# A change to a kernel

A Trainium2 kernel in Tile for eight cores. Each change is traced through the code before it is run; then its result is given, and at the end why.

## The inputs

From the reference program:

~~~python
kernel_name = 'mk_adaln_d1_jaxref_r4_e0b12a'
_drawn_inputs = setup_float32
def setup_float32(seed: int=0):
    np.random.seed(seed)
    _w = jnp.asarray
    def _L0_attn_setup():
        import jax, jax.numpy as jnp
        import numpy as np
        key = jax.random.key(0)
        k1, k2, k3 = jax.random.split(key, 3)
        N, S, D = (8, 512, 256)
        x = jax.random.normal(k1, (N, S, D), dtype=jnp.float32)
        std = np.sqrt(2.0 / D).astype(np.float32)
        w_lhs = jax.random.normal(k2, (1, 1, D), dtype=jnp.float32) * std
        w_rhs = jax.random.normal(k3, (1, 1, D), dtype=jnp.float32) * std
        return {'x': x, 'w_lhs': w_lhs, 'w_rhs': w_rhs}
    _L0_attn_in = _L0_attn_setup()
    def _L0_ffn_setup():
        import jax, jax.numpy as jnp
        import numpy as np
        HIDDEN = 256
        INTER = 1024
        key = jax.random.key(0)
        k1, k2, k3, k4, k5 = jax.random.split(key, 5)
        hidden_states = jax.random.normal(k1, (4, 512, HIDDEN), dtype=jnp.float32)
        W1 = jax.random.normal(k2, (HIDDEN, INTER), dtype=jnp.float32) * (1.0 / np.sqrt(HIDDEN))
        b1 = jax.random.normal(k3, (INTER,), dtype=jnp.float32) * 0.02
        W2 = jax.random.normal(k4, (INTER, HIDDEN), dtype=jnp.float32) * (1.0 / np.sqrt(INTER))
        b2 = jax.random.normal(k5, (HIDDEN,), dtype=jnp.float32) * 0.02
        return {'hidden_states': hidden_states, 'W1': W1, 'b1': b1, 'W2': W2, 'b2': b2}
    _L0_ffn_in = _L0_ffn_setup()
    _L0_c = _w((lambda *s: np.random.randn(*s).astype(np.float32) * 0.05)(8, 256))
    _L0_wmod = _w((lambda *s: np.random.randn(*s).astype(np.float32) * 0.05)(256, 6 * 256) * 256 ** (-0.5))
    _d = {'L0_attn_x': _L0_attn_in['x'], 'L0_attn_w_lhs': _L0_attn_in['w_lhs'], 'L0_attn_w_rhs': _L0_attn_in['w_rhs'], 'L0_ffn_W1': _L0_ffn_in['W1'], 'L0_ffn_b1': _L0_ffn_in['b1'], 'L0_ffn_W2': _L0_ffn_in['W2'], 'L0_ffn_b2': _L0_ffn_in['b2'], 'L0_c': _L0_c, 'L0_wmod': _L0_wmod}
    _x0 = _d['L0_attn_x']
    _d['L0_attn_x'] = jax.random.normal(jax.random.fold_in(jax.random.key(0), 1), (8, 1024, 256), dtype=_x0.dtype)
    del _x0
    return _d
def setup_float32(seed=0):
    import zlib
    import numpy as np
    out = dict(_drawn_inputs(seed))
    spreads = {}
    factors = {'L0_attn_w_lhs': 8.0, 'L0_attn_w_rhs': 8.0, 'L0_ffn_b1': 8.0, 'L0_ffn_b2': 8.0}
    for name, (base, spread) in spreads.items():
        noise = np.random.default_rng([zlib.crc32(name.encode()), seed]).standard_normal(out[name].shape)
        drawn = base * np.exp(spread * noise) if base else spread * noise
        out[name] = jnp.asarray(drawn.astype(out[name].dtype))
    for name, factor in factors.items():
        out[name] = (out[name] * factor).astype(out[name].dtype)
    return out
def setup_inputs():
    return {k: jnp.asarray(v).astype(jnp.bfloat16) for k, v in setup_float32(0).items()}
~~~

## The kernel

This version passes the check below.

~~~python
from concourse import mybir
from concourse.libnrt import PhysicalAddress, logical_to_physical_core_id, get_dma_mask_from_physical
from concourse.masks import make_identity
ET = mybir.EngineType
ALU = mybir.AluOpType
ACT = mybir.ActivationFunctionType
AX = mybir.AxisListType
BF = mybir.dt.bfloat16
F32 = mybir.dt.float32
def input_shard_spec():
    return {"L0_attn_x": (("core_a", "core_b", "hbm"), None, None),
            "L0_c": (("core_a", "core_b", "hbm"), None)}
def gather_to_rank0(tc, cc, srcs, slots, ov):
    nc = tc.nc
    for arm in tc.SwitchCoreId(engines=[ET.Pool, ET.SP], n=256):
        base = arm.logical - arm.logical % 8
        r = arm.logical % 8
        node = arm.pa.node_id
        root = PhysicalAddress.from_phys(logical_to_physical_core_id(base, node), node)
        if r == 0:
            cc.wait_entry_barrier(synchronizes=[])
            total = 0
            for q in range(1, 8):
                total += bin(get_dma_mask_from_physical(logical_to_physical_core_id(base + q, node), root.phys)).count("1")
            for j in range(len(srcs)):
                nc.sync.dma_start(out=ov[:, 0, j, :], in_=srcs[j][:])
                cc.wait_inc(cc.sems[j], total, acquire=[slots[j][:]])
                nc.sync.dma_start(out=ov[:, 1:8, j, :], in_=slots[j][:, 1:8, :])
        else:
            mask = get_dma_mask_from_physical(arm.pa.phys, root.phys)
            for j in range(len(srcs)):
                cc.remote_dma(slots[j][:, r, :], srcs[j][:], remote_sem=cc.sems[j],
                              pid=root.pnc, routing_id=root.rid, dma_engine_mask=mask)
def kernel(tc, ins, outs):
    nc = tc.nc
    x, out = ins["L0_attn_x"], outs[0]
    NB = 8
    CEXP = 20.0
    ov = out[:, :, :].rearrange("r (p j) d -> p r j d", j=NB)
    xv = x[0, :, :].rearrange("(p j) d -> p j d", j=NB)
    with tc.sbuf_pool(name="const", bufs=1) as cp, \
            tc.sbuf_pool(name="work", bufs=2) as wp, \
            tc.psum_pool(name="psA", bufs=4) as psA, \
            tc.psum_pool(name="psV", bufs=2) as psV, \
            tc.psum_pool(name="psT", bufs=2) as psT:
        slots = [cp.tile([128, 8, 256], BF, name=f"ev{j}") for j in range(NB)]
        res = [cp.tile([128, 256], BF, name=f"res{j}") for j in range(NB)]
        with tc.collective(replica_groups=[list(range(8))], shared_outs=[e[:] for e in slots], sems=NB) as cc:
            with tc.manual_schedule(engines={ET.PE, ET.Activation, ET.DVE, ET.Pool, ET.SP}):
                cT = cp.tile([128, 2], BF, name="cT")
                wlr = cp.tile([128, 2, 2], BF, name="wlr")
                nc.scalar.dma_start(out=cT[:], in_=ins["L0_c"][0, :].rearrange("(k p) -> p k", p=128))
                nc.scalar.preload_act_table_set("natural_log_exp_and_others")
                xa = [cp.tile([128, 4, 256], BF, name=f"xa{h}") for h in range(2)]
                wm = [cp.tile([128, 2, 512], BF, name=f"wm{h}") for h in range(3)]
                wmv = ins["L0_wmod"][:, :].rearrange("(k p) n -> p k n", p=128)
                w1 = cp.tile([128, 2, 1024], BF, name="w1")
                w2 = cp.tile([128, 8, 256], BF, name="w2")
                b1 = cp.tile([128, 8], BF, name="b1")
                b2r = cp.tile([1, 256], BF, name="b2r")
                nc.sync.dma_start(out=xa[0][:], in_=xv[:, 0:4, :])
                nc.sync.dma_start(out=wlr[:, 0, :], in_=ins["L0_attn_w_lhs"][0, 0, :].rearrange("(k p) -> p k", p=128))
                nc.sync.dma_start(out=wlr[:, 1, :], in_=ins["L0_attn_w_rhs"][0, 0, :].rearrange("(k p) -> p k", p=128))
                nc.sync.dma_start(out=wm[0][:], in_=wmv[:, :, 0:512])
                nc.sync.dma_start(out=xa[1][:], in_=xv[:, 4:8, :])
                nc.sync.dma_start(out=wm[1][:], in_=wmv[:, :, 512:1024])
                nc.sync.dma_start(out=wm[2][:], in_=wmv[:, :, 1024:1536])
                nc.sync.dma_start(out=b2r[:], in_=ins["L0_ffn_b2"][:].rearrange("(o d) -> o d", o=1))
                nc.sync.dma_start(out=w2[:], in_=ins["L0_ffn_W2"][:, :].rearrange("(k p) n -> p k n", p=128))
                nc.sync.dma_start(out=w1[:], in_=ins["L0_ffn_W1"][:, :].rearrange("(k p) n -> p k n", p=128))
                nc.sync.dma_start(out=b1[:], in_=ins["L0_ffn_b1"][:].rearrange("(k p) -> p k", p=128))
                zero = cp.tile([128, 512], BF, name="zero")
                nc.vector.memset(zero[:], 0.0)
                ident = cp.tile([128, 128], BF, name="ident")
                make_identity(nc, ident[:])
                eps = cp.tile([128, 1], F32, name="eps")
                nc.vector.memset(eps[:], 1e-5)
                one = cp.tile([128, 1], F32, name="one")
                nc.vector.memset(one[:], 1.0)
                nC = cp.tile([128, 1], F32, name="nC")
                nc.vector.memset(nC[:], -CEXP)
                ones = cp.tile([1, 128], BF, name="ones")
                nc.gpsimd.memset(ones[:], 1.0)
                vv = [cp.tile([128, 257], BF, name=f"v{i}") for i in range(NB)]
                for i in range(NB):
                    nc.gpsimd.memset(vv[i][:, 256:257], 0.5)
                pw = psA.tile([128, 512], F32, name="pw", tag="a")
                for n in range(11):
                    nc.tensor.matmul(pw[:], lhsT=zero[:, 0:128], rhs=zero[:], start=True, stop=True)
                st = cp.tile([128, 8, 6], F32, name="st")
                mv = cp.tile([128, 8, 2], F32, name="mv")
                rs = [cp.tile([128, 2], F32, name=f"rs{q}") for q in range(4)]
                xn = [cp.tile([128, 256], BF, name=f"xn{i}") for i in range(NB)]
                def stats(*blocks):
                    for i in blocks:
                        nc.vector.bn_stats(out=st[:, i, :], in_=xa[i // 4][:, i % 4, :])
                    for i in blocks:
                        nc.vector.bn_aggr(out=mv[:, i, :], in_=st[:, i, :])
                def normalise(i):
                    nc.vector.tensor_scalar(out=xn[i][:], in0=xa[i // 4][:, i % 4, :], scalar1=mv[:, i, 0:1],
                                            scalar2=rs[i // 2][:, i % 2:i % 2 + 1], op0=ALU.subtract, op1=ALU.mult)
                def rstd(q):
                    nc.scalar.activation(out=rs[q][:], in_=mv[:, 2 * q:2 * q + 2, 1], func=ACT.Ln, bias=eps[:])
                    nc.scalar.activation(out=rs[q][:], in_=rs[q][:], func=ACT.Exp, scale=-0.5)
                u = cp.tile([128, 2], F32, name="u")
                ua = cp.tile([128, 2], F32, name="ua")
                sgn = cp.tile([128, 2], F32, name="sgn")
                th = cp.tile([128, 2], F32, name="th")
                sc = cp.tile([128, 2], BF, name="sc")
                scb = cp.tile([128, 2, 128], BF, name="scb")
                nc.gpsimd.tensor_scalar(out=th[:], in0=cT[:], scalar1=-80.0, scalar2=None, op0=ALU.max)
                nc.scalar.activation(out=th[:], in_=th[:], func=ACT.Exp, scale=-1.0)
                nc.scalar.activation(out=th[:], in_=th[:], func=ACT.Ln, bias=one[:])
                nc.scalar.activation(out=th[:], in_=th[:], func=ACT.Exp, scale=-1.0)
                nc.gpsimd.tensor_tensor(out=u[:], in0=wlr[:, 0, :], in1=wlr[:, 1, :], op=ALU.mult)
                nc.gpsimd.tensor_scalar(out=sgn[:], in0=u[:], scalar1=0.0, scalar2=2.0, op0=ALU.is_ge, op1=ALU.mult)
                nc.gpsimd.tensor_tensor(out=sc[:], in0=th[:], in1=cT[:], op=ALU.mult)
                nc.gpsimd.tensor_scalar(out=sgn[:], in0=sgn[:], scalar1=1.0, scalar2=None, op0=ALU.subtract)
                nc.gpsimd.tensor_tensor(out=ua[:], in0=u[:], in1=sgn[:], op=ALU.mult)
                nc.gpsimd.tensor_scalar(out=ua[:], in0=ua[:], scalar1=1e-37, scalar2=None, op0=ALU.max)
                for k in range(2):
                    nc.gpsimd.tensor_copy(out=scb[:, k, :], in_=sc[:, k:k + 1].to_broadcast([128, 128]))
                modT = cp.tile([128, 4, 2], F32, name="modT")
                def columns(half):
                    base = half * 3
                    pm = psV.tile([128, 4], F32, name=f"pm{half}", tag="v")
                    for v in range(2):
                        for h in range(2):
                            col = v * 2 + h
                            off = (base + v) * 256 + h * 128
                            for k in range(2):
                                nc.tensor.matmul(pm[:, col:col + 1], lhsT=wm[off // 512][:, k, off % 512:off % 512 + 128],
                                                 rhs=sc[:, k:k + 1], start=(k == 0), stop=(k == 1))
                    return pm
                stats(0, 1)
                rstd(0)
                stats(2, 3)
                rstd(1)
                nc.scalar.activation(out=ua[:], in_=ua[:], func=ACT.Ln)
                nc.scalar.activation(out=ua[:], in_=ua[:], func=ACT.Exp, scale=0.5)
                pm = columns(0)
                normalise(0)
                normalise(1)
                normalise(2)
                normalise(3)
                nc.vector.tensor_tensor(out=modT[:, 0, :], in0=pm[:, 0:2], in1=ua[:], op=ALU.mult)
                nc.vector.scalar_tensor_tensor(out=modT[:, 1, :], in0=pm[:, 2:4], scalar=1.0, in1=ua[:], op0=ALU.add, op1=ALU.mult)
                aT = [cp.tile([128, 2, 512], BF, name=f"aT{h}") for h in range(2)]
                bT = [cp.tile([128, 2, 512], BF, name=f"bT{h}") for h in range(2)]
                def transposes(h):
                    pts = [psT.tile([128, 512], BF, name=f"ptx{h}{k}", tag="t") for k in range(2)]
                    for j in range(4):
                        for k in range(2):
                            nc.tensor.transpose(pts[k][:, j * 128:(j + 1) * 128], xn[h * 4 + j][:, k * 128:(k + 1) * 128], ident[:])
                    nc.scalar.activation(out=aT[h][:, 0, :], in_=pts[0][:], func=ACT.Identity, bias=modT[:, 0, 0:1], scale=modT[:, 1, 0:1])
                    nc.vector.tensor_scalar(out=aT[h][:, 1, :], in0=pts[1][:], scalar1=modT[:, 1, 1:2], scalar2=modT[:, 0, 1:2],
                                            op0=ALU.mult, op1=ALU.add)
                    for k in (1, 0):
                        nc.vector.tensor_scalar(out=bT[h][:, k, :], in0=aT[h][:, k, :], scalar1=sgn[:, k:k + 1], scalar2=None, op0=ALU.mult)
                P = [cp.tile([128, 1024], BF, name=f"P{i}") for i in range(NB)]
                def scores(i, n):
                    ps = psA.tile([128, 512], F32, name=f"S{i}{n}", tag="a")
                    for k in (1, 0):
                        nc.tensor.matmul(ps[:], lhsT=bT[i // 4][:, k, (i % 4) * 128:(i % 4 + 1) * 128],
                                         rhs=aT[n][:, k, :], start=(k == 1), stop=(k == 0))
                    nc.scalar.activation(out=P[i][:, n * 512:(n + 1) * 512], in_=ps[:], func=ACT.Exp, bias=nC[:], scale=1.0)
                transposes(0)
                stats(4, 5)
                scores(0, 0)
                rstd(2)
                stats(6, 7)
                rstd(3)
                scores(1, 0)
                for i in (4, 5, 6, 7):
                    normalise(i)
                scores(2, 0)
                scores(3, 0)
                prs = []
                def row(h):
                    pr = psV.tile([128, 512], F32, name=f"pr{h}", tag="v")
                    for k in range(2):
                        nc.tensor.matmul(pr[:], lhsT=scb[:, k, :], rhs=wm[h][:, k, :], start=(k == 0), stop=(k == 1))
                    prs.append(pr)
                row(0)
                row(1)
                transposes(1)
                def gate(src, name):
                    mag = cp.tile([128, 256], F32, name=name + "m")
                    nc.vector.tensor_scalar(out=mag[:], in0=src, scalar1=-1.0, scalar2=None, op0=ALU.mult)
                    sg_ = cp.tile([128, 256], F32, name=name + "s")
                    nc.vector.tensor_scalar(out=sg_[:], in0=src, scalar1=0.0, scalar2=0.5, op0=ALU.is_ge, op1=ALU.subtract)
                    nc.vector.tensor_tensor(out=mag[:], in0=mag[:], in1=src, op=ALU.max)
                    g = cp.tile([128, 256], F32, name=name)
                    nc.vector.scalar_tensor_tensor(out=g[:], in0=mag[:], scalar=0.25, in1=sg_[:], op0=ALU.max, op1=ALU.mult)
                    return g
                for i in range(3):
                    scores(i, 1)
                ga = gate(prs[1][:, 0:256], "ga")
                gs = cp.tile([128, 256], F32, name="gs")
                nc.vector.scalar_tensor_tensor(out=gs[:], in0=prs[0][:, 0:256], scalar=2.0, in1=ga[:], op0=ALU.mult, op1=ALU.mult)
                g1 = cp.tile([128, 256], BF, name="g1")
                nc.vector.scalar_tensor_tensor(out=g1[:], in0=prs[0][:, 256:512], scalar=1.0, in1=ga[:], op0=ALU.add, op1=ALU.mult)
                for i in range(NB):
                    nc.vector.tensor_tensor(out=vv[i][:, 0:256], in0=xn[i][:], in1=g1[:], op=ALU.mult)
                xg = []
                for i in range(NB):
                    t = cp.tile([128, 256], F32, name=f"xg{i}")
                    nc.gpsimd.tensor_tensor(out=t[:], in0=xa[i // 4][:, i % 4, :], in1=gs[:], op=ALU.add)
                    xg.append(t)
                scores(3, 1)
                for i in range(4, 6):
                    scores(i, 0)
                    scores(i, 1)
                row(2)
                pm = columns(1)
                gb = gate(prs[2][:, 256:512], "gb")
                gbh = cp.tile([128, 256], BF, name="gbh")
                nc.vector.tensor_scalar(out=gbh[:], in0=gb[:], scalar1=2.0, scalar2=None, op0=ALU.mult)
                nc.vector.tensor_copy(out=modT[:, 2, :], in_=pm[:, 0:2])
                nc.vector.tensor_scalar(out=modT[:, 3, :], in0=pm[:, 2:4], scalar1=1.0, scalar2=None, op0=ALU.add)
                scores(6, 0)
                scores(6, 1)
                pb = psV.tile([128, 256], F32, name="pb", tag="v")
                nc.tensor.matmul(pb[:], lhsT=ones[:], rhs=b2r[:], start=True, stop=True)
                scores(7, 0)
                scores(7, 1)
                gb2 = cp.tile([128, 256], F32, name="gb2")
                nc.vector.scalar_tensor_tensor(out=gb2[:], in0=pb[:], scalar=2.0, in1=gb[:], op0=ALU.mult, op1=ALU.mult)
                w2g = cp.tile([128, 8, 256], BF, name="w2g")
                for k in range(8):
                    nc.gpsimd.tensor_tensor(out=w2g[:, k, :], in0=w2[:, k, :], in1=gbh[:], op=ALU.mult)
                x2T = [cp.tile([128, 2, 256], BF, name=f"x2T{g}") for g in range(4)]
                x1 = [cp.tile([128, 256], F32, name=f"x1{i}") for i in range(NB)]
                xb = [cp.tile([128, 256], F32, name=f"xb{i}") for i in range(NB)]
                x2 = [cp.tile([128, 256], BF, name=f"x2{i}") for i in range(NB)]
                s2 = [cp.tile([128, 6], F32, name=f"s2{i}") for i in range(NB)]
                rl = [cp.tile([128, 1], F32, name=f"rl{i}") for i in range(NB)]
                m2 = [cp.tile([128, 2, 2], F32, name=f"m2{g}") for g in range(4)]
                r2 = [cp.tile([128, 2], F32, name=f"r2{g}") for g in range(4)]
                po = [None] * NB
                def attend(i):
                    pool, tag = (psA, "a") if 2 <= i < 6 else (psV, "v")
                    po[i] = pool.tile([128, 257], F32, name=f"po{i}", tag=tag)
                    for t in range(8):
                        nc.tensor.matmul(po[i][:], lhsT=P[t][:, i * 128:(i + 1) * 128], rhs=vv[t][:], start=(t == 0), stop=(t == 7))
                def residual(g):
                    pair = (2 * g, 2 * g + 1)
                    for i in pair:
                        nc.vector.reciprocal(out=rl[i][:], in_=po[i][:, 256:257])
                    for i in pair:
                        nc.vector.scalar_tensor_tensor(out=x1[i][:], in0=po[i][:, 0:256], scalar=rl[i][:], in1=xg[i][:], op0=ALU.mult, op1=ALU.add)
                    for i in pair:
                        nc.vector.bn_stats(out=s2[i][:], in_=x1[i][:])
                    for i in pair:
                        nc.vector.bn_aggr(out=m2[g][:, i % 2, :], in_=s2[i][:])
                    nc.scalar.activation(out=r2[g][:], in_=m2[g][:, :, 1], func=ACT.Ln, bias=eps[:])
                    nc.scalar.activation(out=r2[g][:], in_=r2[g][:], func=ACT.Exp, scale=-0.5)
                    for i in pair:
                        nc.gpsimd.tensor_tensor(out=xb[i][:], in0=x1[i][:], in1=gb2[:], op=ALU.add)
                def centre(g):
                    for i in (2 * g, 2 * g + 1):
                        nc.vector.tensor_scalar(out=x2[i][:], in0=x1[i][:], scalar1=m2[g][:, i % 2, 0:1], scalar2=r2[g][:, i % 2:i % 2 + 1],
                                                op0=ALU.subtract, op1=ALU.mult)
                def turn(g):
                    p2 = psT.tile([128, 2, 256], BF, name=f"p2{g}", tag="t")
                    for k in range(2):
                        for q in range(2):
                            nc.tensor.transpose(p2[:, k, q * 128:(q + 1) * 128], x2[2 * g + q][:, k * 128:(k + 1) * 128], ident[:])
                    for k in range(2):
                        nc.scalar.activation(out=x2T[g][:, k, :], in_=p2[:, k, :], func=ACT.Identity,
                                             bias=modT[:, 2, k:k + 1], scale=modT[:, 3, k:k + 1])
                hs = [cp.tile([128, 8, 256], BF, name=f"hs{g}") for g in range(4)]
                def ffn1(g, chunks, engines):
                    for n, e in zip(chunks, engines):
                        ph = psA.tile([128, 256], F32, name=f"ph{g}{n}", tag="a")
                        for k in range(2):
                            nc.tensor.matmul(ph[:], lhsT=w1[:, k, n * 128:(n + 1) * 128], rhs=x2T[g][:, k, :], start=(k == 0), stop=(k == 1))
                        if e == "A":
                            nc.scalar.activation(out=hs[g][:, n, :], in_=ph[:], func=ACT.Relu, bias=b1[:, n:n + 1], scale=1.0)
                        else:
                            nc.vector.tensor_scalar(out=hs[g][:, n, :], in0=ph[:], scalar1=b1[:, n:n + 1], scalar2=0.0, op0=ALU.add, op1=ALU.max)
                def ffn2(i):
                    g, q = i // 2, i % 2
                    pf = psV.tile([128, 256], F32, name=f"pf{i}", tag="v")
                    for n in range(8):
                        nc.tensor.matmul(pf[:], lhsT=hs[g][:, n, q * 128:(q + 1) * 128], rhs=w2g[:, n, :], start=(n == 0), stop=(n == 7))
                    nc.vector.tensor_tensor(out=res[i][:], in0=pf[:], in1=xb[i][:], op=ALU.add)
                attend(0)
                attend(1)
                residual(0)
                attend(2)
                attend(3)
                residual(1)
                centre(0)
                attend(4)
                attend(5)
                turn(0)
                residual(2)
                centre(1)
                attend(6)
                attend(7)
                turn(1)
                ffn1(0, range(0, 4), "AAAA")
                residual(3)
                centre(2)
                ffn1(0, range(4, 8), "ADAD")
                centre(3)
                turn(2)
                ffn2(0)
                ffn2(1)
                turn(3)
                for g in range(1, 4):
                    ffn1(g, range(8), "ADADADAD")
                    ffn2(2 * g)
                    ffn2(2 * g + 1)
            gather_to_rank0(tc, cc, res, slots, ov)
~~~

## The check

Each version is built for the chip and then run in the instruction-level simulator with its race detector on. The run must end, and the outputs must be finite and agree with the reference within bounds. A version can fail by a data race, a semaphore race, a deadlock, NaN or inf, wrong values, a read of memory that it has not written, or a refusal by the build. The simulator fills memory that was never written with NaN and refuses most reads of bytes that still belong to an earlier tile. Tile gives a tile its slot at its first write; tiles of one tag take their slots in the order in which the code first writes them, while other ready work may be reordered; a deadlock over slots is found when the kernel is built. The race detector takes semaphore waits and drains, with what follows from them, as order. Queue order serves between TensorE's matmuls and transposes, except in the row-tile case below; on another engine it does not order a compute instruction's write after an earlier compute instruction's read, whatever the distance. It also counts as data races, when nothing orders them, two engines on one PSUM bank and 32-partition quadrant, reads included; two matmuls from different row tiles of one tiling mode into one bank and quadrant; and two Pool instructions in which different Q7 cores both read or both write the same 16 partitions, the cores being counted from each operand's start partition. A wait on an engine's compute instruction covers its earlier compute instructions. Most reads of SBUF or PSUM bytes last written under another tensor's name are refused, padding included.

## Change 1, to the kernel above

~~~diff
--- before.py
+++ after.py
@@ -234,7 +234,7 @@
                 xb = [cp.tile([128, 256], F32, name=f"xb{i}") for i in range(NB)]
                 x2 = [cp.tile([128, 256], BF, name=f"x2{i}") for i in range(NB)]
                 s2 = [cp.tile([128, 6], F32, name=f"s2{i}") for i in range(NB)]
-                rl = [cp.tile([128, 1], F32, name=f"rl{i}") for i in range(NB)]
+                rl = cp.tile([128, NB], F32, name="rl")
                 m2 = [cp.tile([128, 2, 2], F32, name=f"m2{g}") for g in range(4)]
                 r2 = [cp.tile([128, 2], F32, name=f"r2{g}") for g in range(4)]
                 po = [None] * NB
@@ -243,12 +243,13 @@
                     po[i] = pool.tile([128, 257], F32, name=f"po{i}", tag=tag)
                     for t in range(8):
                         nc.tensor.matmul(po[i][:], lhsT=P[t][:, i * 128:(i + 1) * 128], rhs=vv[t][:], start=(t == 0), stop=(t == 7))
-                def residual(g):
+                def residual(g, after_sums=lambda: None, sum_engine=nc.gpsimd):
                     pair = (2 * g, 2 * g + 1)
                     for i in pair:
-                        nc.vector.reciprocal(out=rl[i][:], in_=po[i][:, 256:257])
-                    for i in pair:
-                        nc.vector.scalar_tensor_tensor(out=x1[i][:], in0=po[i][:, 0:256], scalar=rl[i][:], in1=xg[i][:], op0=ALU.mult, op1=ALU.add)
+                        nc.vector.reciprocal(out=rl[:, i:i + 1], in_=po[i][:, 256:257])
+                    after_sums()
+                    for i in pair:
+                        nc.vector.scalar_tensor_tensor(out=x1[i][:], in0=po[i][:, 0:256], scalar=rl[:, i:i + 1], in1=xg[i][:], op0=ALU.mult, op1=ALU.add)
                     for i in pair:
                         nc.vector.bn_stats(out=s2[i][:], in_=x1[i][:])
                     for i in pair:
@@ -256,7 +257,7 @@
                     nc.scalar.activation(out=r2[g][:], in_=m2[g][:, :, 1], func=ACT.Ln, bias=eps[:])
                     nc.scalar.activation(out=r2[g][:], in_=r2[g][:], func=ACT.Exp, scale=-0.5)
                     for i in pair:
-                        nc.gpsimd.tensor_tensor(out=xb[i][:], in0=x1[i][:], in1=gb2[:], op=ALU.add)
+                        sum_engine.tensor_tensor(out=xb[i][:], in0=x1[i][:], in1=gb2[:], op=ALU.add)
                 def centre(g):
                     for i in (2 * g, 2 * g + 1):
                         nc.vector.tensor_scalar(out=x2[i][:], in0=x1[i][:], scalar1=m2[g][:, i % 2, 0:1], scalar2=r2[g][:, i % 2:i % 2 + 1],
@@ -285,6 +286,38 @@
                     for n in range(8):
                         nc.tensor.matmul(pf[:], lhsT=hs[g][:, n, q * 128:(q + 1) * 128], rhs=w2g[:, n, :], start=(n == 0), stop=(n == 7))
                     nc.vector.tensor_tensor(out=res[i][:], in0=pf[:], in1=xb[i][:], op=ALU.add)
+                ok = cp.tile([128, NB], F32, name="ok")
+                okb = cp.tile([128, NB], BF, name="okb")
+                col1 = cp.tile([128, 1], BF, name="col1")
+                nc.gpsimd.memset(col1[:], 1.0)
+                count = cp.tile([1, 1], mybir.dt.int32, name="count")
+                def in_range():
+                    nc.vector.tensor_scalar(out=ok[:], in0=rl[:], scalar1=1e-30, scalar2=None, op0=ALU.is_ge)
+                    nc.vector.scalar_tensor_tensor(out=okb[:], in0=rl[:], scalar=1e30, in1=ok[:], op0=ALU.is_le, op1=ALU.mult)
+                def tally():
+                    pk = psT.tile([1, NB], F32, name="pk", tag="t")
+                    nc.tensor.matmul(pk[:], lhsT=col1[:], rhs=okb[:], start=True, stop=True)
+                    nc.vector.tensor_reduce(out=count[:], in_=pk[:], axis=AX.X, op=ALU.add)
+                def true_max():
+                    for i in range(NB):
+                        Pr = wp.tile([128, 1024], BF, name="Pr")
+                        nm = wp.tile([128, 2], F32, name="nm")
+                        ps = []
+                        for n in range(2):
+                            p_ = psA.tile([128, 512], F32, name=f"M{i}{n}", tag="a")
+                            for k in range(2):
+                                nc.tensor.matmul(p_[:], lhsT=bT[i // 4][:, k, (i % 4) * 128:(i % 4 + 1) * 128],
+                                                 rhs=aT[n][:, k, :], start=(k == 0), stop=(k == 1))
+                            nc.vector.tensor_reduce(out=nm[:, n:n + 1], in_=p_[:], axis=AX.X, op=ALU.max, negate=True)
+                            ps.append(p_)
+                        nc.vector.tensor_tensor(out=nm[:, 0:1], in0=nm[:, 0:1], in1=nm[:, 1:2], op=ALU.min)
+                        for n in range(2):
+                            nc.scalar.activation(out=Pr[:, n * 512:(n + 1) * 512], in_=ps[n][:], func=ACT.Exp, bias=nm[:, 0:1], scale=1.0)
+                        pt = psT.tile([128, NB, 128], BF, name=f"Mt{i}", tag="t")
+                        for t in range(NB):
+                            nc.tensor.transpose(pt[:, t, :], Pr[:, t * 128:(t + 1) * 128], ident[:])
+                        for t in range(NB):
+                            nc.vector.tensor_copy(out=P[t][:, i * 128:(i + 1) * 128], in_=pt[:, t, :])
                 attend(0)
                 attend(1)
                 residual(0)
@@ -301,11 +334,23 @@
                 attend(7)
                 turn(1)
                 ffn1(0, range(0, 4), "AAAA")
-                residual(3)
+                residual(3, after_sums=in_range)
+                tally()
                 centre(2)
                 ffn1(0, range(4, 8), "ADAD")
+                turn(2)
+                good = nc.values_load(count[0:1, 0:1], engines=[ET.PE, ET.Activation, ET.DVE], min_val=0, max_val=1024)
+                with tc.If(good < 1024):
+                    true_max()
+                    for g in range(4):
+                        attend(2 * g)
+                        attend(2 * g + 1)
+                        residual(g, sum_engine=nc.vector)
+                        if g < 3:
+                            centre(g)
+                            turn(g)
+                    ffn1(0, range(8), "ADADADAD")
                 centre(3)
-                turn(2)
                 ffn2(0)
                 ffn2(1)
                 turn(3)
~~~

### Trace

1. Hunks in order, without judgement.
 - `rl` changes from eight [128,1] F32 tiles to one [128,8] tile.
 - `residual` gains the `after_sums` hook and `sum_engine`. The reciprocals write `rl[:, i:i+1]`.
 - The `xb` addition goes through `sum_engine`, which defaults to Pool.
 - New SBUF names are `ok`, `okb`, `col1`, `count` (int32 [1,1]). New functions are `in_range`, `tally` (PSUM `pk`, tag "t") and `true_max` (`Pr`, `nm` in `wp`; `M{i}{n}` tag "a"; `Mt{i}` tag "t").
 - In the main sequence, `residual(3, after_sums=in_range)`, then `tally()`. `turn(2)` moves before `centre(3)`, followed by `values_load` and a `tc.If` that may redo softmax, attention, residual, centre 0..2, turn 0..2 and `ffn1(0, ...)`.

2. Is all of `rl` written before `in_range` reads `rl[:]`? `residual(0)` writes columns 0,1; `residual(1)` writes 2,3; `residual(2)` writes 4,5. `residual(3)` writes 6,7 and only then runs `after_sums()`. All eight columns exist, under the name `rl`. The reads and writes are all on VectorE; the Trainium skill warns that the engine's DRAIN does not make a same-engine read-after-write safe, so a semaphore is needed. These are plain pool tiles outside any critical section, and Tile tracks the access and emits the wait.

3. Are the operands of the range test legal? `ok` is F32 [128,8], 1 where `rl >= 1e-30`. `okb` is `(rl <= 1e30) * ok` in bf16, exactly 0 or 1. All operands lie in SBUF and start at partition 0, so no quadrant mismatch arises. `col1` is written by Pool before the matmul in `tally` reads it, across engines, tracked.

4. `tally`: lhsT `col1` [128,1] and rhs `okb` [128,8] give out [1,8], matching `pk`. `start=True, stop=True` makes it a one-matmul group in its own bank. Each element is an integer up to 128, and the sum up to 1024 is exact in fp32. `tensor_reduce` reads one PSUM input on VectorE and writes [1,1] int32 to SBUF. Could a low-precision check refuse an add-reduce into int32? The output is a 4-byte type and not a narrow float; the builder's check is not among the printed lines, so no fault rests on it, though it stays a risk.

5. Slots of tag "t" (2 banks). First writes run: `ptx` four times, `p20`, `p21`, `pk`, `p22`. `pk` follows `p20`, whose two ScalarE evacuations are in `turn(0)`, far earlier. `p22` follows `p21`, evacuated in `turn(1)`. Sizes: `ptx` and `p2` 1024 bytes, `pk` 32 bytes, `Mt` 8*128*2 = 2048 bytes, exactly one bank. The pools still total 4+2+2 = 8 banks.

6. Can the program order of the manual schedule cycle?
 - PE: attend 6 and 7, turn(1), ffn1(0, 0..3), `pk`, ffn1(0, 4..7), turn(2).
 - DVE: reciprocals 6,7, `in_range`, the x1 sums, bn, reduce of `pk`, centre(2), the two "D" evacuations.
 - ACT: the four "A" evacuations, `r2[3]`, the remaining "A" ones, the turn(2) evacuations.
 `pk` needs `okb`, which needs attends 0 to 7. centre(2) needs `r2[2]`, already issued by `residual(2)`. turn(2) needs centre(2), which now still precedes it. Every edge points backwards in the text, which leaves no cycle.

7. `values_load` on PE, ACT and DVE reads `count` after the VectorE reduce, a tracked dependency. The value 1024 lies within `min_val=0, max_val=1024`. Does the If body use an engine without the register? `true_max` uses PE, DVE, ACT. `attend` uses PE; `residual` gets `sum_engine=nc.vector`, so its Pool line is replaced; `centre` is DVE; `turn` and `ffn1` use PE, ACT, DVE. Neither Pool nor SP appears. That is the purpose of the parameter, and it closes the engine question.

8. Is the branch taken on these inputs? `u` has spread near 64*2/256 = 0.5, so a score over 256 dimensions has standard deviation of order 8. Among 1024 keys a row maximum is commonly tens. With `CEXP = 20`, sums lie roughly from e^-10 to e^40, hence `rl` from about 1e-18 to 1e5. Both limits 1e-30 and 1e30 are far away, so `good` should be 1024 and the body is skipped.

9. If skipped, is anything after it dependent on a write only inside? `centre(3)` reads `x1`, `m2[3]`, `r2[3]` from the outer `residual(3)`. `ffn2(0)` reads `hs[0]`, complete from 0..3 and 4..7, and `xb` from Pool. `turn(2)` has filled `x2T[2]`. All exist without the branch. `po` entries are rebound to inner tiles in Python, but no later line reads `po`.

10. The body must still build. First trip i=0: `M00`, `M01` take two "a" banks, four exist, and the ScalarE exponentials free them. `Pr`, `nm` rotate over two slots; trip 2 waits for trip 0's transposes and exponentials. `nm` columns 0 and 1 are both written before the `min`. `Mt` alternates over two "t" banks, through i=7. `attend(0)`, `attend(1)` use both "v" banks, freed by `residual(0)`; 2..5 use "a"; 6, 7 take "v" again. In the last trip g=3, centre and turn are skipped, and the outer `centre(3)`, `turn(3)` follow. No slot is held across the block's end.

11. Would its arithmetic be right? `Pr` holds query rows exp(s - max), transposes put key block t into `P[t][:, i block]`, and `attend(i)` contracts over `P[t]` with `vv[t]`. `nm` is the minimum of negated maxima, that is, the negated maximum. `xb`, `m2`, `r2`, `x2T`, `hs[0]` are recomputed. `P` overwrites follow every earlier attend read by tracked dependencies. Row sums are at least about 0.5, so reciprocals stay finite.

12. Space: `Pr` adds 2*2048 bytes and the rest is tens of bytes; growth is small.

13. Weighing. The riskiest new access is the whole-tile read of `rl[:]` in `in_range`, closed by `after_sums()` standing after the last pair's `reciprocal` lines. Next is the register-driven If, closed by the body using only the three loading engines. The remaining doubt is a builder rule on the int32 reduce or on control flow in a manual schedule, which no printed line settles. The forecast is that the outputs equal the earlier version's and the check passes.

Verdict before the run: it passes the check (chance of passing: 80 in 100).

### Result

The version was refused by the build.

~~~text
ValueError: Not accumulating in float32! This might be a precision bug. Fix or silence `with nc.allow_low_precision(reason=...):`
~~~

## Trying a fix

The build refuses an add `tensor_reduce` whose result is not float32 when it stands outside `nc.allow_low_precision(reason=...)`. The line is `nc.vector.tensor_reduce(out=count[:], in_=pk[:], axis=AX.X, op=ALU.add)` in `tally`, where `count` is int32; step 4 raised this rule only as a risk and let it pass. The change's int32 `count` as the target of that sum sets the fault off. The `tensor_reduce` in `true_max` takes a maximum into the F32 tile `nm` and needs no change. The repair tried here is to sum the eight columns of `pk` in float32 and still give `values_load` an int32. A float32 tile for the sum, followed by a converting `tensor_copy` into `count`, supplies both. Making `count` itself float32 would hand the branch a float's bit pattern, and silencing the check would leave the reduction as it is.

~~~diff
--- before.py
+++ after.py
@@ -291,4 +291,5 @@
                 col1 = cp.tile([128, 1], BF, name="col1")
                 nc.gpsimd.memset(col1[:], 1.0)
+                total_f = cp.tile([1, 1], F32, name="total_f")
                 count = cp.tile([1, 1], mybir.dt.int32, name="count")
                 def in_range():
@@ -298,5 +299,6 @@
                     pk = psT.tile([1, NB], F32, name="pk", tag="t")
                     nc.tensor.matmul(pk[:], lhsT=col1[:], rhs=okb[:], start=True, stop=True)
-                    nc.vector.tensor_reduce(out=count[:], in_=pk[:], axis=AX.X, op=ALU.add)
+                    nc.vector.tensor_reduce(out=total_f[:], in_=pk[:], axis=AX.X, op=ALU.add)
+                    nc.vector.tensor_copy(out=count[:], in_=total_f[:])
                 def true_max():
                     for i in range(NB):
~~~

The sum now lands in a float32 tile, which is what the message asks for, and a copy is no accumulation. Each column of `pk` is at most 128, so the total of at most 1024 converts to int32 exactly. The new tile costs 4 bytes of data per partition, and Tile orders the copy after the reduction. The remaining risk is a second refusal that the first hid, likely at `values_load` or `tc.If` inside the manual schedule. Chance of passing: 80 in 100.

The patched version passed the check.

The run confirms that the build accepts a float32 sum followed by a converting copy, and that `values_load` and `tc.If` build in this schedule; the patched version was not run on a chip. It does not show that the branch was taken. The patch cures the fault for the check. It gives up no part of the change and adds one small VectorE copy and one tile.

## Why change 1 failed

The builder wants an add-reduction to accumulate in float32, or to stand inside `nc.allow_low_precision(reason=...)`. The rule comes from the message, and it goes by the type of the output, not by whether this sum could lose anything. The Trainium skill's VectorE page describes fp32 internal compute with integers exact below 2^24. Before the change the kernel had no `tensor_reduce`, so none of its lines could meet the rule.

On a chip. The build refuses this version, so no program exists and nothing reaches a chip.

The trace in hindsight. Step 4 went wrong. It asked the right question, "Could a low-precision check refuse an add-reduce into int32?", then set it aside with "The output is a 4-byte type and not a narrow float". That assumes the check goes by element width, and nothing printed supports it; the message asks for float32, not for a width. Step 13 kept the int32 reduce as a remaining doubt and still forecast a pass.

The patched version keeps the If body and its engines as steps 7 and 10 read them, and it builds. The pass does not show whether the branch was taken, so the estimate in step 8 is not tested by it.

To carry over. When a change adds a `tensor_reduce` with `ALU.add`, check that its output tile is F32 or that the line stands under `nc.allow_low_precision`. Here an int32 output outside that block tripped the builder although the sum is exact.
